# LayerNorm preparation (epsilon add and mean negation) for the two attention-side norms moved from GpSimd to ScalarE

A Trainium2 kernel in raw Bass, reviewed for correctness before it was run.

## The reference

~~~python
import numpy as np
import jax
import jax.numpy as jnp
def _softmax(x, axis=-1):
    return jax.nn.softmax(x, axis=axis)
def _gelu(x):
    return jax.nn.gelu(x, approximate=True)
def _silu(x):
    return jax.nn.silu(x)
def _sigmoid(x):
    return jax.nn.sigmoid(x)
def _layernorm(x, axis=-1, eps=1e-05):
    m = jnp.mean(x, axis=axis, keepdims=True)
    v = jnp.var(x, axis=axis, keepdims=True)
    return (x - m) / jnp.sqrt(v + eps)
def _scatter_add(tgt, idx, src, axis=0):
    return tgt.at[idx].add(src)
def _segment_sum(src, seg, n):
    return jax.ops.segment_sum(src, seg, n)
kernel_name = 'mk_sandwich_d1_jaxref_r8_1482c4'
def setup_inputs(seed: int=0):
    np.random.seed(seed)
    _w = jnp.asarray
    def _L0_attn_setup():
        import jax, jax.numpy as jnp
        import numpy as np
        B, N, E = (2, 256, 256)
        H, D = (16, 128)
        BASE = 10000.0
        def rope(t, offset=0):
            d = t.shape[-1]
            pos = jnp.arange(t.shape[1], dtype=jnp.float32) + offset
            inv = BASE ** (-jnp.arange(0, d, 2, dtype=jnp.float32) / d)
            ang = pos[:, None] * inv[None, :]
            cos = jnp.cos(ang)[None, :, None, :]
            sin = jnp.sin(ang)[None, :, None, :]
            t1, t2 = (t[..., :d // 2], t[..., d // 2:])
            return jnp.concatenate([t1 * cos - t2 * sin, t2 * cos + t1 * sin], axis=-1)
        key = jax.random.key(seed)
        ks = jax.random.split(key, 6)
        s = lambda k, shape, fan: jax.random.normal(k, shape, jnp.float32) / np.sqrt(fan)
        return {'x': jax.random.normal(ks[0], (B, N, E), jnp.float32), 'Wq': s(ks[1], (H * D, E), E), 'Wkv': s(ks[2], (2 * D, E), E), 'Wkvh': s(ks[3], (2 * H, E), E), 'Wg': s(ks[4], (2 * H, E), E), 'Wout': s(ks[5], (E, H * D), H * D)}
    _L0_attn_in = _L0_attn_setup()
    def _L0_ffn_setup():
        import jax, jax.numpy as jnp
        import numpy as np
        GROUP_SIZE = 64
        def ternary_quant(w_fp32, g=GROUP_SIZE):
            w = w_fp32.astype(jnp.bfloat16)
            w_g = w.reshape(-1, g)
            scale = jnp.clip(jnp.mean(jnp.abs(w_g), axis=-1, keepdims=True), 1e-08, None)
            q = jnp.clip(jnp.round(w_g / scale), -1, 1)
            w_hat = (q * scale).reshape(w.shape)
            return w + jax.lax.stop_gradient(w_hat - w)
        def rms_norm(x):
            eps = jnp.finfo(x.dtype).eps.astype(jnp.float32)
            xf = x.astype(jnp.float32)
            inv = jax.lax.rsqrt(jnp.mean(xf * xf, axis=-1, keepdims=True) + eps)
            return (xf * inv).astype(x.dtype)
        key = jax.random.key(seed)
        k1, k2, k3 = jax.random.split(key, 3)
        B, S, D = (2, 256, 256)
        H = 4 * D
        x = jax.random.normal(k1, (B, S, D), dtype=jnp.float32).astype(jnp.bfloat16)
        w_gate_up = jax.random.normal(k2, (2 * H, D), dtype=jnp.float32) * 0.02
        w_proj = jax.random.normal(k3, (D, H), dtype=jnp.float32) * 0.02
        return {'x': x, 'w_gate_up': w_gate_up, 'w_proj': w_proj}
    _L0_ffn_in = _L0_ffn_setup()
    _d = {'L0_attn_x': _L0_attn_in['x'], 'L0_attn_Wq': _L0_attn_in['Wq'], 'L0_attn_Wkv': _L0_attn_in['Wkv'], 'L0_attn_Wkvh': _L0_attn_in['Wkvh'], 'L0_attn_Wg': _L0_attn_in['Wg'], 'L0_attn_Wout': _L0_attn_in['Wout'], 'L0_ffn_w_gate_up': _L0_ffn_in['w_gate_up'], 'L0_ffn_w_proj': _L0_ffn_in['w_proj']}
    _x0 = _d['L0_attn_x']
    _d['L0_attn_x'] = jax.random.normal(jax.random.fold_in(jax.random.key(seed), 1), (16, 256, 256), dtype=_x0.dtype)
    del _x0
    return _d
def reference(L0_attn_x, L0_attn_Wq, L0_attn_Wkv, L0_attn_Wkvh, L0_attn_Wg, L0_attn_Wout, L0_ffn_w_gate_up, L0_ffn_w_proj):
    def _L0_attn_ref(x, Wq, Wkv, Wkvh, Wg, Wout):
        import jax, jax.numpy as jnp
        import numpy as np
        B, N, E = (2, 256, 256)
        H, D = (16, 128)
        BASE = 10000.0
        def rope(t, offset=0):
            d = t.shape[-1]
            pos = jnp.arange(t.shape[1], dtype=jnp.float32) + offset
            inv = BASE ** (-jnp.arange(0, d, 2, dtype=jnp.float32) / d)
            ang = pos[:, None] * inv[None, :]
            cos = jnp.cos(ang)[None, :, None, :]
            sin = jnp.sin(ang)[None, :, None, :]
            t1, t2 = (t[..., :d // 2], t[..., d // 2:])
            return jnp.concatenate([t1 * cos - t2 * sin, t2 * cos + t1 * sin], axis=-1)
        b, n, _ = x.shape
        q = (x @ Wq.T).reshape(b, n, H, D)
        kv = x @ Wkv.T
        kv_head = x @ Wkvh.T
        g = x @ Wg.T
        log_f = jnp.concatenate([jnp.zeros((b, 1, 2 * H), jnp.float32), jax.nn.log_sigmoid(g)], axis=1)
        log_f_cumsum = jnp.cumsum(log_f, axis=1)[:, :-1]
        kv_head = kv_head * jnp.exp(log_f_cumsum)
        kv_head = jnp.cumsum(kv_head, axis=1)
        kp, vp = (kv[..., :D], kv[..., D:])
        kh, vh = (kv_head[..., :H], kv_head[..., H:])
        k = jnp.einsum('bnd,bnh->bnhd', kp, kh)
        v = jnp.einsum('bnd,bnh->bnhd', vp, vh)
        q = rope(q)
        k = rope(k)
        scale = 1.0 / np.sqrt(D)
        scores = jnp.einsum('bnhd,bmhd->bhnm', q, k) * scale
        mask = jnp.tril(jnp.ones((n, n), bool))
        scores = jnp.where(mask[None, None], scores, -jnp.inf)
        p = jax.nn.softmax(scores, axis=-1)
        o = jnp.einsum('bhnm,bmhd->bnhd', p, v).reshape(b, n, H * D)
        return o @ Wout.T
    def _L0_ffn_ref(x, w_gate_up, w_proj):
        import jax, jax.numpy as jnp
        import numpy as np
        GROUP_SIZE = 64
        def ternary_quant(w_fp32, g=GROUP_SIZE):
            w = w_fp32.astype(jnp.bfloat16)
            w_g = w.reshape(-1, g)
            scale = jnp.clip(jnp.mean(jnp.abs(w_g), axis=-1, keepdims=True), 1e-08, None)
            q = jnp.clip(jnp.round(w_g / scale), -1, 1)
            w_hat = (q * scale).reshape(w.shape)
            return w + jax.lax.stop_gradient(w_hat - w)
        def rms_norm(x):
            eps = jnp.finfo(x.dtype).eps.astype(jnp.float32)
            xf = x.astype(jnp.float32)
            inv = jax.lax.rsqrt(jnp.mean(xf * xf, axis=-1, keepdims=True) + eps)
            return (xf * inv).astype(x.dtype)
        wq_gu = ternary_quant(w_gate_up)
        gu = jnp.einsum('bsd,hd->bsh', x, wq_gu)
        gate, up = jnp.split(gu, 2, axis=-1)
        h = jax.nn.silu(gate) * up
        hn = rms_norm(h)
        wq_p = ternary_quant(w_proj)
        return jnp.einsum('bsh,dh->bsd', hn, wq_p)
    x = L0_attn_x
    x = x + _layernorm(_L0_attn_ref(_layernorm(x, axis=-1), L0_attn_Wq, L0_attn_Wkv, L0_attn_Wkvh, L0_attn_Wg, L0_attn_Wout), axis=-1)
    x = x + _layernorm(_L0_ffn_ref(_layernorm(x, axis=-1), L0_ffn_w_gate_up, L0_ffn_w_proj), axis=-1)
    return x
_drawn_inputs = setup_inputs
def setup_inputs(seed=0):
    import zlib
    import numpy as np
    out = dict(_drawn_inputs(seed))
    spreads = {}
    factors = {}
    for name, (base, spread) in spreads.items():
        noise = np.random.default_rng([zlib.crc32(name.encode()), seed]).standard_normal(out[name].shape)
        drawn = base * np.exp(spread * noise) if base else spread * noise
        out[name] = jnp.asarray(drawn.astype(out[name].dtype))
    for name, factor in factors.items():
        out[name] = (out[name] * factor).astype(out[name].dtype)
    return out
~~~

## The kernel before

This version passed the check below.

Parts that the change does not touch are left out, as marked.

~~~python
from contextlib import ExitStack
import numpy as np
import concourse.bass as bass
from concourse import mybir
F32 = mybir.dt.float32
F32R = mybir.dt.float32r
BF16 = mybir.dt.bfloat16
ACT = mybir.ActivationFunctionType
ALU = mybir.AluOpType
AX = mybir.AxisListType
P = 128
BATCH, N, E = 16, 256, 256
H, D = 16, 128
FF = 4 * E
GROUP = 64
LN_EPS = 1e-5
RMS_EPS = float(np.finfo(np.float32).eps)
ROPE_BASE = 10000.0
NT = N // P
ET = E // P
TILES = BATCH * NT
HP = 2
PAIRS = H // HP
STEPS = BATCH * PAIRS
FT = FF // P
MASKED = -1e30
ARENA = 15360
LAG = dict(project=0, cos=0, swap=0, key=0, rope=1, score=1, softmax=2, turn=3, value=4, out=5)
DRAIN = LAG["out"] + 3
VH_STEP = 1
FRONT = dict(move=-1, turn=0, split=0, split_lo=1, keys=1, gates=2, gates_one=2, key_cos=3, key_swap=3, key_rope=4,
             decay_a=3, decay_b=4, coef=5, weigh=5, sum=5, store=6, made=5, taken=5, turned=6, values_hi=7, values_lo=7, vh=7)
AHEAD = dict(stats_a=3, stats_b=4, invert=5, norm_a=6, norm_b=6, move=7)
FIRST = dict(stats_a=0, stats_b=0, invert=0, norm_a=1, norm_b=1, turn=2, split=2, split_lo=3, keys=3, gates=4,
             gates_one=4, key_cos=5, key_swap=5, key_rope=6, decay_a=5, decay_b=6, coef=6, weigh=6, sum=6,
             store=6, values=6, values_hi=7, values_lo=7, vh_late=7)
TAIL = dict(copy=5, stats=7, invert=9, norm_a=11, norm_b=12, add=14)
TAIL_LAST = dict(copy=5, stats=6, invert=6, norm_a=7, norm_b=7, add=7)
FLAG = dict(stats=0, norm=0, turn=1, up=2, sum=3, down=3, z=3, out=4)
FDRAIN = FLAG["out"]
FLEAD = 8
UNIT0 = dict(stats=-4, invert=-3, norm_a=-2, norm_b=-1, turn=0, split=0, split_lo=1, up=PAIRS + 1, multiply=PAIRS + 2)
FSTART = PAIRS + 1
FC = 2
WSTEP = dict(cast=5, sum=6, scale=7, above=9, below=10, decide=14, sign=16, change=17, finish=18, turn=23, copy=23,
             store_chunk=23, next_load=13)
CHUNKS = 6
ROUND = 2 * PAIRS
ROWS_STEP = 1
KH_LEAD = 2
PLACE_DVE = {PAIRS - 6: 0, PAIRS - 4: 1, PAIRS - 2: 2, PAIRS: 3}
PLACE_POOL = {PAIRS: 4, PAIRS + 1: 5}
def sandwich_kernel(nc, x, wq, wkv, wkvh, wg, wout, wgu, wproj, rope, out):
    ctx = ExitStack()
    with ctx:
        def sb(name, shape, dt=F32):
            return ctx.enter_context(nc.sbuf_tensor(name, shape, dt))
        def sem(name):
            return ctx.enter_context(nc.semaphore(name))
        X = sb("X", [P, TILES, E])
# ... lines 61 to 108 left out
        T = [carve(HP, 3 * P) for _ in range(2)]
# ... lines 110 to 131 left out
        QF = 4
# ... lines 133 to 183 left out
        rows_dram = nc.dram_tensor("w_rows", [CHUNKS + 1, P, FF], F32, kind="Internal").ap()
        tern_dram = nc.dram_tensor("w_tern_t", [CHUNKS, P, FF // 2], F32, kind="Internal").ap()
        kh_dram = nc.dram_tensor("kh_rows", [BATCH, H, N], F32, kind="Internal").ap()
        psum = ctx.enter_context(nc.psum_tensor("psum", [P, 8, 512], F32))
        bank = [psum[:, i, :] for i in range(8)]
        Q_BANK, O_BANK, Y_BANK, F_BANK = bank[0], bank[5], bank[6], bank[7]
        S_BANK, PT_BANK = bank[1:3], bank[3:5]
        Z_BANK = [bank[4], bank[6]]
# ... lines 192 to 248 left out
        def pair_at(g0, s, lag):
# ... lines 250 to 252 left out
            return g, (s - lag) % PAIRS, s < lag
        def front_at(g0, s, stage):
            if g0 == 0 and FIRST.get(stage) == s:
                return PAIRS
            if g0 + 2 * PAIRS < STEPS and AHEAD.get(stage) == s:
                return g0 + 2 * PAIRS
            if 0 < g0 and g0 + PAIRS < STEPS and FRONT.get(stage) == s:
                return g0 + PAIRS
        def tail_at(g0, s, stage):
            if g0 == STEPS and TAIL_LAST[stage] == s:
                return g0 - PAIRS
# ... lines 264 to 311 left out
        LATER, LATER_STEPS = 2 + QF // 2, (4, 7, 11, 15, 17, 18)
        FIRST_BANK = S_BANK[1]
# ... lines 314 to 335 left out
        def _(sp):
# ... lines 337 to 375 left out
            def batch(g0, par, steps):
                for s in range(steps):
# ... lines 378 to 385 left out
                    if not is_first(g0, s) and not is_first(g0, s - 1):
                        spread_kh(g0, s + KH_LEAD)
                    c0 = front_at(g0, s, "move")
                    if c0 is not None:
                        sp.wait_ge(ln1_done, c0 + PAIRS)
                        at_least(sp, xt_turned, c0)
                        spread_blocks(xn, x_moved)
                    c0 = front_at(g0, s, "key_swap")
                    if c0 is not None:
                        sp.wait_ge(k_sin_done, c0 + PAIRS)
# ... lines 396 to 428 left out
            for u in range(1, 4):
                move_x2(u)
            for u in range(BATCH - 2):
                sp.wait_ge(res_done, u + 1)
                sp.dma_start(out_rows[:, u * NT:(u + 1) * NT, :], res[u % 2]).then_inc(stored[u % 2], 16)
                if u + 4 < BATCH:
                    move_x2(u + 4)
            sp.wait_ge(res_done, BATCH - 1)
            sp.dma_start(out_rows[:, TILES - 2 * NT:TILES - NT, :], res[0]).then_inc(stored[0], 16)
            for t in range(NT):
                sp.wait_ge(*((tile_done, t + 1) if t < NT - 1 else (res_done, BATCH)))
                sp.dma_start(out_rows[:, TILES - NT + t, :], res[1][:, t, :]).then_inc(stored[1], 16)
            sp.wait_ge(stored[0], 16 * BATCH // 2)
            sp.wait_ge(stored[1], 16 * BATCH // 2 + 16)
        @block.gpsimd
        def _(pool):
            nc.gpsimd.memset(minus_half[:, :], -0.5).then_inc(zeroed, 1)
            nc.gpsimd.memset(ident[:, :], 0.0).then_inc(zeroed, 1)
            nc.gpsimd.memset(ident_bf[:, :], 0.0).then_inc(zeroed, 1)
            nc.gpsimd.memset(eps[:, :], LN_EPS).then_inc(zeroed, 1)
            nc.gpsimd.memset(mask[:, :], 0.0).then_inc(zeroed, 1)
            nc.gpsimd.memset(minus_one, -1.0).then_inc(zeroed, 1)
            pool.wait_ge(zeroed, 6)
            for m in (ident, ident_bf):
                nc.gpsimd.affine_select(out=m[:, :], in_=m[:, :], compare_op=ALU.not_equal, fill=1.0, base=0,
                                        pattern=[[-1, P]], channel_multiplier=1).then_inc(consts, 1)
            masked_fill = pool.to_reg(MASKED)
            nc.gpsimd.affine_select(out=mask[:, P:2 * P], in_=mask[:, P:2 * P], compare_op=ALU.is_ge, fill=masked_fill, base=0,
                                    pattern=[[-1, P]], channel_multiplier=1).then_inc(consts, 1)
            def invert_x(c0):
                pool.wait_ge(ln1_aggr, c0 + PAIRS)
                at_least(pool, ln1_done, c0)
                nc.gpsimd.tensor_tensor(ln1_rstd, ln1_agg[:, :, 1], eps[:, 0:1].to_broadcast([P, NT]), ALU.add)\
                    .then_inc(ln1_eps, PAIRS)
                nc.gpsimd.tensor_tensor(ln1_minus, ln1_agg[:, :, 0], minus_one, ALU.mult).then_inc(ln1_neg, PAIRS)
                pool.wait_ge(ln1_eps, c0 + PAIRS)
                nc.gpsimd.tensor_tensor(ln1_rstd, ln1_rstd, minus_half[:, 0:NT], ALU.pow).then_inc(ln1_inv, PAIRS)
                pool.wait_ge(ln1_inv, c0 + PAIRS)
                pool.wait_ge(ln1_neg, c0 + PAIRS)
                nc.gpsimd.tensor_tensor(ln1_bias, ln1_minus, ln1_rstd, ALU.mult).then_inc(ln1_biased, PAIRS)
            def key_rope(c0, par):
                pool.wait_ge(k_swapped, (c0 + PAIRS) * 32 // PAIRS)
                pool.wait_ge(k_cos_done, c0 + PAIRS)
                at_least(pool, k_scaled, c0 - PAIRS)
                nc.gpsimd.tensor_tensor(keys[par], k_cos, k_swap, ALU.add).then_inc(k_ready, PAIRS)
            def invert_y(c0):
                pool.wait_ge(ln2_aggr, c0 + PAIRS)
                nc.gpsimd.tensor_tensor(ln2_rstd, ln2_agg[:, :, 1], eps[:, 0:1].to_broadcast([P, NT]), ALU.add)\
                    .then_inc(ln2_eps, PAIRS)
                nc.gpsimd.tensor_tensor(ln2_minus, ln2_agg[:, :, 0], minus_one, ALU.mult).then_inc(ln2_neg, PAIRS)
                pool.wait_ge(ln2_eps, c0 + PAIRS)
                nc.gpsimd.tensor_tensor(ln2_rstd, ln2_rstd, minus_half[:, 0:NT], ALU.pow).then_inc(ln2_inv, PAIRS)
                pool.wait_ge(ln2_inv, c0 + PAIRS)
                pool.wait_ge(ln2_neg, c0 + PAIRS)
                nc.gpsimd.tensor_tensor(ln2_bias, ln2_minus, ln2_rstd, ALU.mult).then_inc(ln2_biased, PAIRS)
            def residual(c0):
                pool.wait_ge(ln2_done, c0 + 2 * PAIRS)
                xs = x_tiles(c0)
                nc.gpsimd.tensor_tensor(xs, xs, y_norm, ALU.add).then_inc(x1_done, PAIRS)
            def queries_sin(g0, s):
                at = pair_at(g0, s, LAG["rope"])
                if at:
                    g, p, _ = at
                    swap, spread = q_swap[p % 2], sinq.unsqueeze(1).to_broadcast([P, HP, N])
                    pool.wait_ge(q_swapped, g + 1)
                    nc.gpsimd.tensor_tensor(swap, swap, spread, ALU.mult).then_inc(q_sined, 1)
            def queries_add(g0, s):
                at = pair_at(g0, s, LAG["rope"])
                if at:
                    g, p, _ = at
                    pool.wait_ge(q_sined, g + 1)
                    pool.wait_ge(q_cosined, g + 1)
                    at_least(pool, s_ready, (g - 2) * HP + HP)
                    nc.gpsimd.tensor_tensor(q_rot[p % 2], q_cos[p % 2], q_swap[p % 2], ALU.add).then_inc(q_roped, 1)
            def scale_keys(g0, par, s):
                at = pair_at(g0, s, LAG["key"])
                if at:
                    g, p, _ = at
                    if p == 0:
                        pool.wait_ge(k_ready, g0 + PAIRS)
                    pool.wait_ge(kh_in[p % 4], (g0 + p // 4 * 4) * 4 + 16)
                    at_least(pool, s_ready, (g - 2) * HP + HP)
                    if is_first(g0, g - 1):
                        pool.wait_ge(k_scaled, 1)
                    nc.gpsimd.tensor_tensor(k_head[p % 2], keys[par].unsqueeze(1).to_broadcast([P, HP, N]), kh_all[p % 4],
                                            ALU.mult).then_inc(k_scaled, 1)
            def normalise(g0, s):
                at = pair_at(g0, s, LAG["softmax"])
                if at:
# ... lines 518 to 520 left out
                    pool.wait_ge(p_inv, g + 1)
                    nc.gpsimd.tensor_tensor(tb, tb, r.unsqueeze(3).to_broadcast([P, HP, 3, P]), ALU.mult).then_inc(p_ready, 1)
            def weights_scale(g0, s):
                c0 = chunk_at(g0, s, "scale")
                if c0 is not None:
                    pool.wait_ge(wt_summed, chunks_done(c0))
                    nc.gpsimd.tensor_scalar(w_scale, w_sums, 1.0 / GROUP, 1e-8, ALU.mult, ALU.max).then_inc(wt_scaled, ROUND)
                    nc.gpsimd.tensor_scalar(w_half, w_sums, 0.5 / GROUP, 0.5e-8, ALU.mult, ALU.max)\
                        .then_inc(wt_scaled, ROUND)
                    nc.gpsimd.tensor_scalar(w_below, w_sums, -0.5 / GROUP, -0.5e-8, ALU.mult, ALU.min)\
                        .then_inc(wt_scaled, ROUND)
            def split_hidden(u, i, c):
# ... lines 533 to 536 left out
            def invert_x2(u):
                pool.wait_ge(x2_aggr, u * 2 * NT + 2 * NT)
                at_least(pool, x2_norm, u * NT)
                nc.gpsimd.tensor_tensor(x2_rstd, x2_agg[:, :, 1], eps[:, :].to_broadcast([P, NT]), ALU.add)\
                    .then_inc(x2_eps, 1)
                nc.gpsimd.tensor_tensor(x2_minus, x2_agg[:, :, 0], minus_one, ALU.mult).then_inc(x2_neg, 1)
                pool.wait_ge(x2_eps, u + 1)
                nc.gpsimd.tensor_tensor(x2_rstd, x2_rstd, minus_half[:, 0:NT], ALU.pow).then_inc(x2_inv, 1)
                pool.wait_ge(x2_neg, u + 1)
                pool.wait_ge(x2_inv, u + 1)
                nc.gpsimd.tensor_tensor(x2_bias, x2_minus, x2_rstd, ALU.mult).then_inc(x2_biased, 1)
            def invert_z(u, i):
                pool.wait_ge(z_floored, u + 1)
                pool.wait_ge(z_aggr, u * 2 * NT + 2 * NT)
                at_least(pool, z_norm, u * NT)
                nc.gpsimd.tensor_tensor(z_rstd, z_agg[:, :, 1], z_floor[i], ALU.add).then_inc(z_eps, 1)
                nc.gpsimd.tensor_tensor(z_minus, z_agg[:, :, 0], minus_one, ALU.mult).then_inc(z_neg, 1)
                pool.wait_ge(z_eps, u + 1)
                nc.gpsimd.tensor_tensor(z_rstd, z_rstd, minus_half[:, 0:NT], ALU.pow).then_inc(z_inv, 1)
                pool.wait_ge(z_neg, u + 1)
                pool.wait_ge(z_inv, u + 1)
                nc.gpsimd.tensor_tensor(z_bias, z_minus, z_rstd, ALU.mult).then_inc(z_biased, 1)
            def add_x(u, i):
                pool.wait_ge(z_norm, u * NT + NT)
                at_least(pool, stored[i], (u - i) * 8)
                if isinstance(u, int) and u == BATCH - 2:
                    pool.wait_ge(h_summed, BATCH)
                nc.gpsimd.tensor_tensor(res[i], zn[i], x_batch(u), ALU.add).then_inc(res_done, 1)
            def place_down(g0, s):
                c = place_at(g0, s, PLACE_POOL)
# ... lines 567 to 636 left out
        def _(pe):
# ... lines 638 to 670 left out
            def turn_x(c0, par):
                at_least(pe, vh_copied, c0)
                if c0 == 0:
                    for t in range(NT):
                        pe.wait_ge(ln1_done, (t + 1) * (PAIRS // NT))
                        for k in range(ET):
                            last = nc.tensor.transpose(FIRST_BANK[:, k * N + t * P:k * N + (t + 1) * P],
                                                       xn[:, t, k * P:(k + 1) * P], ident[:, :])
                    last.then_inc(xt_turned, PAIRS)
                    return
                pe.wait_ge(ln1_done, c0 + PAIRS)
                for k in range(ET):
                    for t in range(NT):
# ... lines 684 to 903 left out
            def batch(g0, par, steps):
                for s in range(steps):
# ... lines 906 to 915 left out
                    if is_first(g0, s - VH_STEP):
                        turn_vh(0, 0)
                    c0 = front_at(g0, s, "vh_late")
                    if c0 is not None:
                        turn_vh(c0, 1 - par)
                    c0 = front_at(g0, s, "keys")
                    if c0 is not None:
                        project_keys(c0, 1 - par)
# ... lines 924 to 930 left out
                    if is_first(g0, s):
                        pe.wait_ge(q_swapped, 1)
                        keep_busy(Q_BANK, 3)
                        spread_first()
                    c0 = front_at(g0, s, "turn")
                    if c0 == PAIRS:
                        turn_x(c0, 1 - par)
                    c0 = front_at(g0, s, "values")
                    if c0 is not None:
                        project_values(c0, 1 - par)
                    c0 = front_at(g0, s, "made")
                    if c0 is not None:
                        make_values(c0, 1 - par)
                    c0 = front_at(g0, s, "turned")
                    if c0 is not None:
                        turn_values(c0, 1 - par)
                    if first_unit_at(g0, s, "turn"):
                        turn_x2(0, 0)
                    project_out(g0, par, s)
                    if first_unit_at(g0, s, "up"):
                        up(0, 0, 0)
                    early_unit_step(g0, s, step)
            pe.wait_ge(consts, 3)
            keep_busy(F_BANK, 9)
            turn_weight(0)
            keep_busy(F_BANK, 2)
            turn_weight(1)
            keep_busy(F_BANK, 3)
            turn_x(0, 0)
            turn_weight(2)
            first_keys()
            over_batches(pe, batch)
            over_units(pe, step)
        @block.scalar
        def _(act):
            def weight_hi(i):
                what, hi, _, b, _ = turns[i]
                o, view = turn_target(what, hi)
                act.wait_ge(w_turned, i + 1)
                nc.scalar.activation(o, view(bank[b]), ACT.Copy).then_inc(w_hi_done, 1)
            def norm_x(c0, tiles):
                xs = x_tiles(c0)
                act.wait_ge(ln1_biased, c0 + PAIRS)
                at_least(act, xt_turned, c0)
                for t in tiles:
                    o, i_ = (xn[:, t, :], xs[:, t, :]) if c0 < 2 * PAIRS else (by_rows(xn, t), by_blocks(xs[:, t, :]))
                    nc.scalar.activation(o, i_, ACT.Identity, bias=ln1_bias[:, t:t + 1],
                                         scale=ln1_rstd[:, t:t + 1]).then_inc(ln1_done, PAIRS // NT)
            def norm_y(c0, tiles):
                act.wait_ge(ln2_biased, c0 + PAIRS)
                act.wait_ge(x1_done, c0 + PAIRS)
                for t in tiles:
                    nc.scalar.activation(y_norm[:, t, :], y_sb[:, t, :], ACT.Identity, bias=ln2_bias[:, t:t + 1],
                                         scale=ln2_rstd[:, t:t + 1]).then_inc(ln2_done, PAIRS // NT)
            def split_x(c0, par):
                act.wait_ge(xt_turned, c0 + PAIRS)
                at_least(act, q_ready, c0 - PAIRS)
                nc.scalar.activation(xt_hi[par][:, :, :].rearrange("p k n -> p (k n)"), F_BANK if c0 else FIRST_BANK, ACT.Copy)\
                    .then_inc(xt_hi_done, PAIRS)
            def swap_first_keys():
                act.wait_ge(k_sin_done, PAIRS)
                nc.scalar.activation(k_swap[0:D // 2, :], k_turned[D // 2:D, :], ACT.Copy).then_inc(k_swapped, 16)
                nc.scalar.activation(k_swap[D // 2:D, :], k_turned[0:D // 2, :], ACT.Copy).then_inc(k_swapped, 16)
            def gates(c0):
                act.wait_ge(kg_ready, c0 + PAIRS)
                nc.scalar.activation(F_BANK[2 * H:4 * H, N:2 * N], F_BANK[2 * H:4 * H, N:2 * N], ACT.Exp, scale=-1.0)\
                    .then_inc(gate_exp, PAIRS)
            def values_hi(c0, par):
                act.wait_ge(v_ready, c0 + PAIRS)
                at_least(act, o_ready, c0 - PAIRS)
                nc.scalar.activation(vals_hi[par][:, :, :].rearrange("p t d -> p (t d)"),
                                     (F_BANK if c0 else FIRST_BANK)[:, 0:N], ACT.Copy)\
                    .then_inc(v_hi_done, PAIRS)
            def take_values(c0):
                act.wait_ge(v_made, c0 - PAIRS)
                at_least(act, v_ready, c0)
                nc.scalar.activation(v_flat, F_BANK[:, 0:N], ACT.Copy).then_inc(v_taken, PAIRS)
            def copy_y(c0):
                act.wait_ge(y_added, c0 + PAIRS)
                act.wait_ge(ln2_done, c0 + PAIRS)
                nc.scalar.activation(y_sb.rearrange("p t e -> p (t e)"), Y_BANK, ACT.Copy).then_inc(y_copied, PAIRS)
            def swap(g0, s):
                at = pair_at(g0, s, LAG["swap"])
                if at:
# ... lines 1015 to 1018 left out
                    flat = q_swap[p % 2].rearrange("p h n -> p (h n)")
                    nc.scalar.activation(flat[0:half, :], Q_BANK[half:D, :], ACT.Copy)
                    nc.scalar.activation(flat[half:D, :], Q_BANK[0:half, :], ACT.Copy).then_inc(q_swapped, 1)
            def exponent(g0, s):
                at = pair_at(g0, s, LAG["softmax"])
                if at:
# ... lines 1025 to 1027 left out
                    for j in range(HP):
                        act.wait_ge(s_max, head_count(g, j))
                        nc.scalar.activation(tb[:, j, 0:2 * P], tb[:, j, 0:2 * P], ACT.Exp, scale=-1.0,
                                             bias=nmax[p % 4][:, 2 * j:2 * j + 1], accum_out=rsum[p % 4][:, 2 * j:2 * j + 1])
                        nc.scalar.activation(tb[:, j, 2 * P:3 * P], tb[:, j, 2 * P:3 * P], ACT.Exp, scale=-1.0,
                                             bias=nmax[p % 4][:, 2 * j + 1:2 * j + 2],
                                             accum_out=rsum[p % 4][:, 2 * j + 1:2 * j + 2]).then_inc(p_exp, 1)
            def split_pt(g0, par, s):
                at = pair_at(g0, s, LAG["turn"])
                if at:
# ... lines 1038 to 1042 left out
                    for j in range(HP):
                        h, b = H + p * HP + j, PT_BANK[j]
                        act.wait_ge(pt_ready, head_count(g, j))
                        nc.scalar.activation(pt_hi[p % 2][:, j * N:(j + 1) * N], b[:, 0:N], ACT.Copy, scale=vh[:, 0, h:h + 1])
                        nc.scalar.activation(pt_hi[p % 2][:, HP * N + j * P:HP * N + (j + 1) * P], b[:, N:N + P], ACT.Copy,
                                             scale=vh[:, 1, h:h + 1]).then_inc(pt_hi_done, 1)
            def split_o(g0, s):
                at = pair_at(g0, s, LAG["value"])
                if at:
                    g, p, _ = at
                    act.wait_ge(o_ready, g + 1)
                    at_least(act, y_added, g - 1)
                    nc.scalar.activation(o_hi[p % 2].rearrange("p h n -> p (h n)"), O_BANK, ACT.Copy).then_inc(o_hi_done, 1)
            def weights_cast(g0, s):
                c0 = chunk_at(g0, s, "cast")
                if c0 is not None:
                    act.wait_ge(wt_in, chunks_done(c0))
                    at_least(act, wt_done, chunks_done(c0) - ROUND)
                    nc.scalar.activation(w_bf, w_stage, ACT.Copy).then_inc(wt_cast, ROUND)
            def weights_copy(g0, s):
                c0 = chunk_at(g0, s, "copy")
                if c0 is not None:
                    act.wait_ge(wt_turned, chunks_done(c0))
                    nc.scalar.activation(w_turned_bf.bitcast(BF16), F_BANK.bitcast(BF16), ACT.Copy).then_inc(wt_copied, ROUND)
            def first_silu(g0, s):
                if isinstance(g0, int) and g0 + s == STEPS + 1:
                    nc.scalar.activation(small3[:, 50:51], minus_one[:, 0:1], ACT.Silu)
            def activate(u, i, c):
                act.wait_ge(gate_ready, u * (FT // FC) + (c + 1))
                at_least(act, h_ready, u * (FT // FC) + (c - 1))
                nc.scalar.activation(sig[c % 2], bank[c % 2 * 2], ACT.Silu).then_inc(gate_silu, 1)
            def high_hidden(u, i, c):
                tiles = slice(c * FC, (c + 1) * FC)
                act.wait_ge(h_ready, u * (FT // FC) + (c + 1))
                at_least(act, z_ready, u - 1)
                nc.scalar.activation(ht_hi[i][:, tiles, :], hid[i][:, tiles, :], ACT.Copy).then_inc(ht_hi_done, 1)
            def square_hidden(u, i, c):
                tiles = slice(c * FC, (c + 1) * FC)
# ... lines 1081 to 1083 left out
            def norm_x2(u, i, tiles=range(NT)):
# ... lines 1085 to 1088 left out
                for t in tiles:
                    o, i_ = x2_rows(u, i)[:, t, :], x_batch(u)[:, t, :]
                    if u > 0:
                        o, i_ = by_rows(x2_rows(u, i), t), by_blocks(i_)
                    nc.scalar.activation(o, i_, ACT.Identity, bias=x2_bias[:, t:t + 1],
                                         scale=x2_rstd[:, t:t + 1]).then_inc(x2_norm, 1)
            def norm_z(u, i):
                act.wait_ge(z_biased, u + 1)
                at_least(act, res_done, u - 1)
                for t in range(NT):
                    nc.scalar.activation(zn[i][:, t, :], Z_BANK[i][:, t * E:(t + 1) * E], ACT.Identity, bias=z_bias[:, t:t + 1],
                                         scale=z_rstd[:, t:t + 1]).then_inc(z_norm, 1)
            def split_x2(u, i):
                act.wait_ge(x2_turned, u + 1)
                if u == 0:
                    act.wait_ge(q_ready, STEPS - PAIRS)
                at_least(act, up_ready, (u - 1) * (FT // FC))
                nc.scalar.activation(x2_hi[i][:, :, :].rearrange("p k n -> p (k n)"), F_BANK, ACT.Copy)\
                    .then_inc(x2_hi_done, 1)
            def step(u0, s):
# ... lines 1109 to 1111 left out
                at = unit_at(u0, s, FLAG["up"])
                if at:
                    if at[0] > 0:
                        activate(*at, 0)
                    high_hidden(*at, 0)
                    activate(*at, 1)
                at = unit_at(u0, s, FLAG["up"])
                if at:
                    high_hidden(*at, 1)
                    square_hidden(*at, 0)
                    square_hidden(*at, 1)
                at = unit_at(u0, s, FLAG["turn"])
                if at and at[0] > 0:
                    split_x2(*at)
                at = unit_at(u0, s, FLAG["up"])
                if at:
                    activate(*at, 2)
                    high_hidden(*at, 2)
                    activate(*at, 3)
                    square_hidden(*at, 2)
                at = unit_at(u0, s, FLAG["norm"])
                if at and at[0] > 0:
                    norm_x2(*at)
                at = unit_at(u0, s, FLAG["up"])
                if at:
                    high_hidden(*at, 3)
                    square_hidden(*at, 3)
            def batch(g0, par, steps):
                for s in range(steps):
                    exponent(g0, s)
                    first_silu(g0, s)
                    c0 = front_at(g0, s, "gates")
                    if c0 is not None:
                        gates(c0)
                    c0 = tail_at(g0, s, "copy")
                    if c0 is not None:
                        copy_y(c0)
                    c0 = front_at(g0, s, "values_hi")
                    if c0 is not None:
                        values_hi(c0, 1 - par)
                    if g0 < STEPS:
                        split_o(g0, s)
                    split_pt(g0, par, s)
                    if g0 == STEPS:
                        split_o(g0, s)
                    swap(g0, s)
                    if not is_first(g0, s) and not is_first(g0, s - 1):
                        for i in later_turns(g0, s):
                            weight_hi(i)
                    c0 = front_at(g0, s, "split")
                    if c0 is not None:
                        split_x(c0, 1 - par)
                    for t, stage in enumerate(("norm_a", "norm_b")):
                        c0 = tail_at(g0, s, stage)
                        if c0 is not None:
                            norm_y(c0, (t,))
                        c0 = front_at(g0, s, stage)
                        if c0 is not None:
                            norm_x(c0, (t,))
                    c0 = front_at(g0, s, "taken")
                    if c0 is not None:
                        take_values(c0)
                    weights_cast(g0, s)
                    for t, stage in enumerate(("norm_a", "norm_b")):
                        if first_unit_at(g0, s, stage):
                            norm_x2(0, 0, (t,))
                    if first_unit_at(g0, s, "split"):
                        split_x2(0, 0)
                    if first_unit_at(g0, s, "up"):
                        activate(0, 0, 0)
                    early_unit_step(g0, s, step)
                    if is_first(g0, s):
                        weight_hi(3)
                        values_hi(0, 0)
                    if is_first(g0, s) or is_first(g0, s - 1):
                        for i in later_turns(g0, s):
                            weight_hi(i)
                    weights_copy(g0, s)
            weight_hi(0)
            norm_x(0, range(NT))
            weight_hi(1)
            split_x(0, 0)
            weight_hi(2)
            gates(0)
            swap_first_keys()
            over_batches(act, batch)
            over_units(act, step)
        @block.vector
        def _(dve):
            nc.vector.memset(whg_hi[:, :, 4 * H:P].bitcast(F32), 0.0).then_inc(ln2_done, PAIRS)
            nc.vector.memset(whg_lo[:, :, 4 * H:P].bitcast(F32), 0.0).then_inc(x1_done, PAIRS)
            nc.vector.memset(small[:, 94:96], 0.0).then_inc(kh_in[0], 16)
            nc.vector.memset(ones[:, :], 1.0).then_inc(wt_copied, ROUND)
            nc.vector.memset(gate_mark, 0.0).then_inc(wt_stored, 16)
            def weight_lo(i):
                what, hi, lo, b, _ = turns[i]
                o, view = turn_target(what, lo)
                dve.wait_ge(w_hi_done, i + 1)
                nc.vector.tensor_tensor(o, view(bank[b]), turn_target(what, hi)[0].bitcast(F32), ALU.subtract)\
                    .then_inc(w_lo_done, 1)
            def stats_x(c0, tiles):
                xs = x_tiles(c0)
                if c0 == 2 * PAIRS:
                    dve.wait_ge(x_half, 16)
                if c0 == STEPS // 2:
                    dve.wait_ge(x_rest, 16)
                for t in tiles:
                    nc.vector.bn_stats(ln1_stat[:, t, :], xs[:, t, :]).then_inc(ln1_stats, PAIRS // NT)
            def gather_x(c0):
                dve.wait_ge(ln1_stats, c0 + PAIRS)
                for t in range(NT):
                    nc.vector.bn_aggr(ln1_agg[:, t, :], ln1_stat[:, t, :]).then_inc(ln1_aggr, PAIRS // NT)
            def turn_x(c0):
                dve.wait_ge(x_moved, (c0 // PAIRS - 1) * 64)
# ... lines 1226 to 1236 left out
            def keys_cos(c0):
                dve.wait_ge(gate_exp, c0 + PAIRS)
                at_least(dve, k_ready, c0)
                nc.vector.tensor_tensor(k_cos, F_BANK[:, 0:N], cosk, ALU.mult).then_inc(k_cos_done, PAIRS)
            def keys_sin(c0):
                dve.wait_ge(gate_exp, c0 + PAIRS)
                at_least(dve, k_swapped, c0 * 32 // PAIRS)
                nc.vector.tensor_tensor(k_turned, F_BANK[:, 0:N], sink, ALU.mult).then_inc(k_sin_done, PAIRS)
            def gates_one(c0):
                dve.wait_ge(gate_exp, c0 + PAIRS)
                at_least(dve, decay_done, c0)
                nc.vector.tensor_scalar(gate_e[rows, :], F_BANK[2 * H:4 * H, N:2 * N], 1.0, None, ALU.add)\
                    .then_inc(gate_one, PAIRS)
            def decay_rows(c0):
# ... lines 1251 to 1258 left out
            def coefs(c0):
                dve.wait_ge(decay_done, c0 + PAIRS)
                nc.vector.tensor_tensor_scan(coef[rows, :], ones[2 * H:4 * H, :].to_broadcast([2 * H, N]),
                                             decay_rows(c0), 1.0, ALU.mult, ALU.mult).then_inc(coef_done, PAIRS)
            def weigh_kv(c0):
                dve.wait_ge(coef_done, c0 + PAIRS)
                nc.vector.tensor_tensor(F_BANK[rows, N + 1:2 * N], F_BANK[rows, N + 1:2 * N], coef[rows, 0:N - 1], ALU.mult)\
                    .then_inc(kvw_done, PAIRS)
            def sum_kv(c0, par):
# ... lines 1268 to 1288 left out
            def gather_y(c0):
                dve.wait_ge(ln2_stats, c0 + PAIRS)
                for t in range(NT):
                    nc.vector.bn_aggr(ln2_agg[:, t, :], ln2_stat[:, t, :]).then_inc(ln2_aggr, PAIRS // NT)
            def scale_first():
                dve.wait_ge(kh_spread, 1)
# ... lines 1295 to 1297 left out
            def queries_cos(g0, s):
                at = pair_at(g0, s, LAG["cos"])
                if at:
# ... lines 1301 to 1303 left out
                    nc.vector.tensor_tensor(q_cos[p % 2], heads(Q_BANK, N), cosq.unsqueeze(1).to_broadcast([P, HP, N]),
                                            ALU.mult).then_inc(q_cosined, 1)
            def maxima(g0, s, j):
                at = pair_at(g0, s, LAG["score"])
# ... lines 1308 to 1383 left out
            def weights_finish(g0, s):
                c0 = chunk_at(g0, s, "finish")
                if c0 is not None:
                    dve.wait_ge(wt_changed, chunks_done(c0))
                    nc.vector.tensor_tensor(w_tern, w_bf, w_signs, ALU.add).then_inc(wt_done, ROUND)
            def place_up(g0, s):
                c = place_at(g0, s, PLACE_DVE)
# ... lines 1391 to 1396 left out
            def multiply(u, i, c):
# ... lines 1398 to 1402 left out
                nc.vector.tensor_tensor(hid[i][:, tiles, :].rearrange("p f n -> p (f n)"), sig[c % 2], bank[c % 2 * 2 + 1],
                                        ALU.mult).then_inc(h_ready, 1)
            def split_last(u, i, c):
                tiles = slice(c * FC, (c + 1) * FC)
# ... lines 1407 to 1409 left out
            def add_squares(u, i, c):
                a, b = (squares[i][:, k * FC:(k + 1) * FC, :] for k in (0, c))
                dve.wait_ge(h_squared, u * (FT // FC) + (c + 1))
                at_least(dve, h_added, u * 3 + (c - 1))
                nc.vector.tensor_tensor(a, a, b, ALU.add).then_inc(h_added, 1)
            def fold_squares(u, i):
                a, b = (squares[i][:, k, :] for k in range(FC))
                dve.wait_ge(h_added, u * 3 + 3)
                nc.vector.tensor_tensor(a, a, b, ALU.add).then_inc(h_summed, 1)
            def stats_x2(u):
                dve.wait_ge(x1_done, u * PAIRS + 2 * PAIRS)
# ... lines 1421 to 1426 left out
            def sum_floor(u, i):
                dve.wait_ge(sum_ready, u + 1)
                at_least(dve, z_eps, u - 1)
                nc.vector.tensor_reduce(z_square, heads(O_BANK[:, 0:NT * P], P), AX.X, ALU.add).then_inc(z_squares, 1)
                dve.wait_ge(z_squares, u + 1)
                nc.vector.tensor_scalar(z_floor[i], z_square, LN_EPS / FF, LN_EPS * RMS_EPS, ALU.mult, ALU.add)\
# ... lines 1433 to 1615 left out
_INS = ["L0_attn_x", "L0_attn_Wq", "L0_attn_Wkv", "L0_attn_Wkvh", "L0_attn_Wg", "L0_attn_Wout", "L0_ffn_w_gate_up",
        "L0_ffn_w_proj"]
def kernel(**inputs):
# ... lines 1619 to 1623 left out
    args = [nc.dram_tensor(name, a.shape, F32, kind="ExternalInput").ap() for name, a in arrays.items()]
    out = nc.dram_tensor("out", (BATCH, N, E), F32, kind="ExternalOutput").ap()
# ... lines 1626 to 1628 left out
~~~

## The change

The change takes work off GpSimd. For the input norm and the attention-output norm, ScalarE now computes `variance + eps` and `-mean` in the new helpers `prepare_x` and `prepare_y`. GpSimd keeps only the power and the bias product. The existing semaphores `ln1_eps`, `ln1_neg`, `ln2_eps` and `ln2_neg` carry the handover, and the new calls sit at the existing `invert` steps, with one call at the head of ScalarE's prologue for batch 0.

~~~diff
--- before.py
+++ after.py
@@ -455,13 +455,8 @@
             masked_fill = pool.to_reg(MASKED)
             nc.gpsimd.affine_select(out=mask[:, P:2 * P], in_=mask[:, P:2 * P], compare_op=ALU.is_ge, fill=masked_fill, base=0,
                                     pattern=[[-1, P]], channel_multiplier=1).then_inc(consts, 1)
             def invert_x(c0):
-                pool.wait_ge(ln1_aggr, c0 + PAIRS)
-                at_least(pool, ln1_done, c0)
-                nc.gpsimd.tensor_tensor(ln1_rstd, ln1_agg[:, :, 1], eps[:, 0:1].to_broadcast([P, NT]), ALU.add)\
-                    .then_inc(ln1_eps, PAIRS)
-                nc.gpsimd.tensor_tensor(ln1_minus, ln1_agg[:, :, 0], minus_one, ALU.mult).then_inc(ln1_neg, PAIRS)
                 pool.wait_ge(ln1_eps, c0 + PAIRS)
                 nc.gpsimd.tensor_tensor(ln1_rstd, ln1_rstd, minus_half[:, 0:NT], ALU.pow).then_inc(ln1_inv, PAIRS)
                 pool.wait_ge(ln1_inv, c0 + PAIRS)
                 pool.wait_ge(ln1_neg, c0 + PAIRS)
@@ -471,12 +466,8 @@
                 pool.wait_ge(k_cos_done, c0 + PAIRS)
                 at_least(pool, k_scaled, c0 - PAIRS)
                 nc.gpsimd.tensor_tensor(keys[par], k_cos, k_swap, ALU.add).then_inc(k_ready, PAIRS)
             def invert_y(c0):
-                pool.wait_ge(ln2_aggr, c0 + PAIRS)
-                nc.gpsimd.tensor_tensor(ln2_rstd, ln2_agg[:, :, 1], eps[:, 0:1].to_broadcast([P, NT]), ALU.add)\
-                    .then_inc(ln2_eps, PAIRS)
-                nc.gpsimd.tensor_tensor(ln2_minus, ln2_agg[:, :, 0], minus_one, ALU.mult).then_inc(ln2_neg, PAIRS)
                 pool.wait_ge(ln2_eps, c0 + PAIRS)
                 nc.gpsimd.tensor_tensor(ln2_rstd, ln2_rstd, minus_half[:, 0:NT], ALU.pow).then_inc(ln2_inv, PAIRS)
                 pool.wait_ge(ln2_inv, c0 + PAIRS)
                 pool.wait_ge(ln2_neg, c0 + PAIRS)
@@ -967,16 +958,26 @@
                 what, hi, _, b, _ = turns[i]
                 o, view = turn_target(what, hi)
                 act.wait_ge(w_turned, i + 1)
                 nc.scalar.activation(o, view(bank[b]), ACT.Copy).then_inc(w_hi_done, 1)
+            def prepare_x(c0):
+                act.wait_ge(ln1_aggr, c0 + PAIRS)
+                at_least(act, ln1_done, c0)
+                nc.scalar.activation(ln1_rstd, ln1_agg[:, :, 1], ACT.Identity, bias=eps[:, 0:1]).then_inc(ln1_eps, PAIRS)
+                nc.scalar.activation(ln1_minus, ln1_agg[:, :, 0], ACT.Copy, scale=-1.0).then_inc(ln1_neg, PAIRS)
             def norm_x(c0, tiles):
                 xs = x_tiles(c0)
                 act.wait_ge(ln1_biased, c0 + PAIRS)
                 at_least(act, xt_turned, c0)
                 for t in tiles:
                     o, i_ = (xn[:, t, :], xs[:, t, :]) if c0 < 2 * PAIRS else (by_rows(xn, t), by_blocks(xs[:, t, :]))
                     nc.scalar.activation(o, i_, ACT.Identity, bias=ln1_bias[:, t:t + 1],
                                          scale=ln1_rstd[:, t:t + 1]).then_inc(ln1_done, PAIRS // NT)
+            def prepare_y(c0):
+                act.wait_ge(ln2_aggr, c0 + PAIRS)
+                at_least(act, ln2_done, c0 + PAIRS)
+                nc.scalar.activation(ln2_rstd, ln2_agg[:, :, 1], ACT.Identity, bias=eps[:, 0:1]).then_inc(ln2_eps, PAIRS)
+                nc.scalar.activation(ln2_minus, ln2_agg[:, :, 0], ACT.Copy, scale=-1.0).then_inc(ln2_neg, PAIRS)
             def norm_y(c0, tiles):
                 act.wait_ge(ln2_biased, c0 + PAIRS)
                 act.wait_ge(x1_done, c0 + PAIRS)
                 for t in tiles:
@@ -1138,8 +1139,14 @@
                     square_hidden(*at, 3)
             def batch(g0, par, steps):
                 for s in range(steps):
                     exponent(g0, s)
+                    c0 = front_at(g0, s, "invert")
+                    if c0 is not None and c0 > PAIRS:
+                        prepare_x(c0)
+                    c0 = tail_at(g0, s, "invert")
+                    if c0 is not None:
+                        prepare_y(c0)
                     first_silu(g0, s)
                     c0 = front_at(g0, s, "gates")
                     if c0 is not None:
                         gates(c0)
@@ -1160,8 +1167,10 @@
                             weight_hi(i)
                     c0 = front_at(g0, s, "split")
                     if c0 is not None:
                         split_x(c0, 1 - par)
+                    if front_at(g0, s, "invert") == PAIRS:
+                        prepare_x(PAIRS)
                     for t, stage in enumerate(("norm_a", "norm_b")):
                         c0 = tail_at(g0, s, stage)
                         if c0 is not None:
                             norm_y(c0, (t,))
@@ -1186,8 +1195,9 @@
                     if is_first(g0, s) or is_first(g0, s - 1):
                         for i in later_turns(g0, s):
                             weight_hi(i)
                     weights_copy(g0, s)
+            prepare_x(0)
             weight_hi(0)
             norm_x(0, range(NT))
             weight_hi(1)
             split_x(0, 0)
~~~

## The check

The check is the build for the chip, then a run in the instruction-level simulator with its race detector on. The run must end, and the outputs must be finite and agree with the reference within bounds. The ways it can end:

A. it passes
B. a data race: two accesses to the same memory (SBUF, PSUM or DRAM) that nothing orders, a PSUM bank conflict among them
C. a semaphore race: a wait that different increments can meet, or an increment or clear that is not ordered with a wait and can change what the wait sees
D. deadlock or hang: instructions wait on each other for ever, whether the build finds the cycle, the simulator stops, or the run times out
E. NaN or inf turns up in an output or on the way
F. wrong values: finite, but they differ from the reference by more than the check allows
G. a read of memory that was never written or still holds another tile's data, or an access out of bounds
H. the build refuses the kernel: no space, an operand or instruction that the hardware rules do not allow, or a check of the builder such as low-precision accumulation
I. the chip stops the program with an error

## The review, before the run

**Constant `eps` (least trusted).** GpSimd writes it: `nc.gpsimd.memset(eps[:, :], LN_EPS).then_inc(zeroed, 1)`. In the shown code its readers were GpSimd instructions after `pool.wait_ge(zeroed, 6)`. ScalarE now reads it through `bias=eps[:, 0:1]`.

The first such read is `prepare_x(0)`, placed before `weight_hi(0)`, so it is ScalarE's first instruction. Its waits are `act.wait_ge(ln1_aggr, c0 + PAIRS)`, which is 8, and `at_least(act, ln1_done, c0)` with c0 = 0, which asks for nothing. No wait on `zeroed` or `consts` appears at the head of the ScalarE block.

`ln1_aggr` comes from VectorE's `bn_aggr`. That follows `bn_stats` on X, which follows a DMA. VectorE's visible opening is five memsets of its own, with no wait on GpSimd.

The route from GpSimd to ScalarE is `zeroed`, then `consts`, then PE's `pe.wait_ge(consts, 3)`, then `w_turned`, then `weight_hi(0)`. That route now arrives one call too late. The old order started with `weight_hi(0)`, and its `norm_x` also waited for `ln1_biased` from GpSimd.

In time the memset very likely finishes before the input load and the statistics, so the values should be right. Elapsed time is not an ordering, however. Only a GpSimd-derived wait in VectorE's omitted prologue, ahead of `gather_x(0)`, would close this. Nothing shown needs one there.

**`ln1_rstd`, `ln1_minus`.** ScalarE writes them and GpSimd waits `ln1_eps` and `ln1_neg` at c0+8 before use. Each gains 8 per batch from one instruction, so the counts match. Before the next overwrite, ScalarE has waited `ln1_biased` in `norm_x` and also waits `ln1_done` at c0. The old readers are finished. Safe.

**`ln2_rstd`, `ln2_minus`.** `ln2_done` starts at 8 from the VectorE memset and gains 8 per batch from `norm_y`. It therefore equals c0+8 just before batch c0, and `at_least(act, ln2_done, c0 + PAIRS)` is met without waiting for its own batch. Safe.

**`ln1_agg`, `ln2_agg` reuse.** The reader moved to ScalarE, but its completion still feeds `ln1_neg` and `ln1_eps`, then `ln1_biased`, then the norm. Later VectorE writes keep the old chain.

**Later reads of `eps`.** After `weight_hi(0)`, ScalarE has inherited GpSimd's memsets through PE. `prepare_x(8)` onward and every `prepare_y` are ordered.

**Trip coverage.** Batch 0 is prepared in the prologue. Batch 1 uses `front_at(g0, s, "invert") == PAIRS` at g0=0, s=0. The rest use AHEAD step 5 with `c0 > PAIRS`. No batch is prepared twice or skipped. Comparisons of this kind on `c0` and `g0` already exist.

**Deadlock.** ScalarE now blocks on VectorE where GpSimd used to.
- Prologue: this needs `gather_x(0)` before `weight_lo(0)` on VectorE, because `weight_lo(0)` waits for the later `weight_hi(0)`.
- Step 0: `gather_x(8)` must not follow anything that needs `weight_hi(3)`.
- Drain step 6: `gather_y` must not follow unit work that needs the same ScalarE step.

These VectorE orders are omitted. The separate placement of batch 1 suggests that they were considered. Some risk remains.

**Numerics and build.** `Identity` with scale 1 and an eps bias gives the same fp32 sum, and `Copy` with scale -1.0 is an exact negation. Shapes are [P, NT] on both sides. The Trainium skill's "ScalarE: Activation LUTs" page describes the affine as one fused multiply-add and places cheap functions such as copy and identity in every table set, so no accuracy or table concern arises.

Chances: A 0.19, B 0.65, C 0.02, D 0.09, E 0.01, F 0.01, G 0.02, H 0.01, I 0.00.

Forecast: B

## The result

The version failed with a data race.

~~~text
RaceCondition: Single-core race (core 0)
READ(eps) without proper synchronization with prior op WRITE(eps) which is Pool instruction #8, but this READ is only synchronized with Pool instructions through #4.
Prior Instruction I-677 :  PL Memset out=[dt.float32@eps_set:[[1, 128], [1, 1]]] mode=Const constant=925353388  update:S[zeroed]++1
Current Instruction I-11893 : ACT Activation out=[dt.float32@arena_set+11328:[[15360, 128], [1, 2]]] in=[dt.float32@arena_set+11325:[[15360, 128], [2, 2]], dt.float32@eps_set:[[1, 128], [1, 1]], 1, 0] func=ActivationFunctionType.Identity  update:S[ln1_eps]+=8
~~~

## The repair

A later version passed the same check. Against the failing version:

~~~diff
--- before.py
+++ after.py
@@ -450,18 +450,24 @@
             nc.gpsimd.memset(minus_one, -1.0).then_inc(zeroed, 1)
             pool.wait_ge(zeroed, 6)
             for m in (ident, ident_bf):
                 nc.gpsimd.affine_select(out=m[:, :], in_=m[:, :], compare_op=ALU.not_equal, fill=1.0, base=0,
                                         pattern=[[-1, P]], channel_multiplier=1).then_inc(consts, 1)
             masked_fill = pool.to_reg(MASKED)
             nc.gpsimd.affine_select(out=mask[:, P:2 * P], in_=mask[:, P:2 * P], compare_op=ALU.is_ge, fill=masked_fill, base=0,
                                     pattern=[[-1, P]], channel_multiplier=1).then_inc(consts, 1)
             def invert_x(c0):
+                if c0 <= PAIRS:
+                    pool.wait_ge(ln1_aggr, c0 + PAIRS)
+                    at_least(pool, ln1_done, c0)
+                    nc.gpsimd.tensor_tensor(ln1_rstd, ln1_agg[:, :, 1], eps[:, 0:1].to_broadcast([P, NT]), ALU.add)\
+                        .then_inc(ln1_eps, PAIRS)
+                    nc.gpsimd.tensor_tensor(ln1_minus, ln1_agg[:, :, 0], minus_one, ALU.mult).then_inc(ln1_neg, PAIRS)
                 pool.wait_ge(ln1_eps, c0 + PAIRS)
                 nc.gpsimd.tensor_tensor(ln1_rstd, ln1_rstd, minus_half[:, 0:NT], ALU.pow).then_inc(ln1_inv, PAIRS)
                 pool.wait_ge(ln1_inv, c0 + PAIRS)
                 pool.wait_ge(ln1_neg, c0 + PAIRS)
                 nc.gpsimd.tensor_tensor(ln1_bias, ln1_minus, ln1_rstd, ALU.mult).then_inc(ln1_biased, PAIRS)
             def key_rope(c0, par):
                 pool.wait_ge(k_swapped, (c0 + PAIRS) * 32 // PAIRS)
                 pool.wait_ge(k_cos_done, c0 + PAIRS)
                 at_least(pool, k_scaled, c0 - PAIRS)
@@ -1162,20 +1168,18 @@
                     if g0 == STEPS:
                         split_o(g0, s)
                     swap(g0, s)
                     if not is_first(g0, s) and not is_first(g0, s - 1):
                         for i in later_turns(g0, s):
                             weight_hi(i)
                     c0 = front_at(g0, s, "split")
                     if c0 is not None:
                         split_x(c0, 1 - par)
-                    if front_at(g0, s, "invert") == PAIRS:
-                        prepare_x(PAIRS)
                     for t, stage in enumerate(("norm_a", "norm_b")):
                         c0 = tail_at(g0, s, stage)
                         if c0 is not None:
                             norm_y(c0, (t,))
                         c0 = front_at(g0, s, stage)
                         if c0 is not None:
                             norm_x(c0, (t,))
                     c0 = front_at(g0, s, "taken")
                     if c0 is not None:
@@ -1190,19 +1194,18 @@
                         activate(0, 0, 0)
                     early_unit_step(g0, s, step)
                     if is_first(g0, s):
                         weight_hi(3)
                         values_hi(0, 0)
                     if is_first(g0, s) or is_first(g0, s - 1):
                         for i in later_turns(g0, s):
                             weight_hi(i)
                     weights_copy(g0, s)
-            prepare_x(0)
             weight_hi(0)
             norm_x(0, range(NT))
             weight_hi(1)
             split_x(0, 0)
             weight_hi(2)
             gates(0)
             swap_first_keys()
             over_batches(act, batch)
             over_units(act, step)
~~~

## Which parts matter

Each of these was run through the same check:

- only the part of the repair at lines 459 to 459 (from `pool.wait_ge(ln1_eps, c0 + PAIRS)`) of the failing version: failed with a data race, as before
- only the part of the repair at lines 1171 to 1172 (from `if front_at(g0, s, "invert") == PAIRS:`) of the failing version: failed with a data race, as before
- only the part of the repair at lines 1199 to 1199 (from `prepare_x(0)`) of the failing version: deadlocked ("DeadlockException: Deadlock detected! / simulate(): machine quiescent with 22 timeline(s) still parked — deadlock: /   core 0 I-11894: parked on SemWait { wait: SyncWait { sync_type: semaphore, id: 119, ant_name: Some("ln1_biased"), wait_mode: sem_ge_imm, wait_value: Some(8), wait_reg: None }, receive_overhead_ns: 4 }")
- the repair without its part at lines 459 to 459 (from `pool.wait_ge(ln1_eps, c0 + PAIRS)`) of the failing version: deadlocked ("DeadlockException: Deadlock detected! / simulate(): machine quiescent with 22 timeline(s) still parked — deadlock: /   core 0 I-11894: parked on SemWait { wait: SyncWait { sync_type: semaphore, id: 119, ant_name: Some("ln1_biased"), wait_mode: sem_ge_imm, wait_value: Some(8), wait_reg: None }, receive_overhead_ns: 4 }")
- the repair without its part at lines 1171 to 1172 (from `if front_at(g0, s, "invert") == PAIRS:`) of the failing version: deadlocked ("DeadlockException: Deadlock detected! / simulate(): machine quiescent with 6 timeline(s) still parked — deadlock: /   core 0 I-11919: parked on SemWait { wait: SyncWait { sync_type: semaphore, id: 116, ant_name: Some("ln1_aggr"), wait_mode: sem_ge_imm, wait_value: Some(16), wait_reg: None }, receive_overhead_ns: 4 }")
- the repair without its part at lines 1199 to 1199 (from `prepare_x(0)`) of the failing version: failed with a data race, as before

## Why

**The fault.** `prepare_x(0)` is the first call in ScalarE's prologue, ahead of `weight_hi(0)`. It reads the constant through `bias=eps[:, 0:1]`. GpSimd writes that constant with `nc.gpsimd.memset(eps[:, :], LN_EPS).then_inc(zeroed, 1)`.

Before the change, the reads of `eps` that were moved ran on GpSimd itself, after `pool.wait_ge(zeroed, 6)`. On ScalarE the read waits only for `ln1_aggr` to reach 8. With c0 = 0, `at_least(act, ln1_done, c0)` asks for nothing. `ln1_aggr` is raised by VectorE's `bn_aggr`, which says nothing about GpSimd's memset.

The path that does order ScalarE behind the memset runs `zeroed`, `consts`, `pe.wait_ge(consts, 3)`, `w_turned`, and then the wait in `weight_hi(0)`. That wait stands one call after the read.

**The message.** It names exactly this pair. The write is the Pool memset with constant 925353388, the bit pattern of 1e-5. The read is an ACT `Identity` with `eps_set` as its bias, a two-element output and the update `S[ln1_eps]+=8`. The memset is Pool instruction #8, and the read is ordered with Pool only through #4. By which path it is ordered with #4 is not shown.

**The repair.** Deleting `prepare_x(0)` removes the race. The repair without that deletion failed with the race as before. The GpSimd part alone, and the `prepare_x(PAIRS)` deletion alone, also left it.

The deletion alone deadlocks. In ScalarE's order, `norm_x(0)` waits for `ln1_biased` at 8, and any later `prepare_x` stands after it. In GpSimd's `invert_x(0)`, the wait for `ln1_eps` at 8 stands before the multiply that raises `ln1_biased`. With `prepare_x(0)` gone, nothing raises `ln1_eps` ahead of that wait. So ScalarE waits for GpSimd, and GpSimd waits for an increment that ScalarE can issue only later. The block under `if c0 <= PAIRS:` supplies the increment from GpSimd. The repair without this block stopped at the same wait.

This is a cure, not a silencing. For c0 = 0 and 8 the `eps` read is back on GpSimd behind `pool.wait_ge(zeroed, 6)`. ScalarE's first `eps` read is then `prepare_x(16)`, at step 5 of the batch with g0 = 0. By then ScalarE has passed `weight_hi(0)` and the GpSimd-raised `ln1_biased`.

**A second fault.** The deletion of `prepare_x(PAIRS)` has nothing to do with the race. With that call kept and the rest of the repair applied, the run deadlocked on `ln1_aggr` at 16, the value that `prepare_x(8)` waits for.

In ScalarE's step 0 that call stands before `weight_hi(3)` and `values_hi(0, 0)`. A likely cycle is that VectorE needs one of those before its `gather_x(8)`. VectorE's order there is left out, and the message does not name the parked engine, so this is an inference. That variant also prepared batch 1 on both engines, so it is not the failing version exactly. It is still likely that the failing version would have deadlocked there once the race was gone.

`prepare_y` and `prepare_x` for c0 > 8 stay in the passing version, and the check found no fault in them.

**Not settled.** Adding a ScalarE wait on `consts` before `prepare_x(0)` should order the `eps` read. It was not run, and the second fault may well have stopped it.

## On a chip

The missing order is real on a chip: the Trainium skill's architecture overview says engines run in parallel, synchronise only through semaphores, and that unsynced access to shared memory is a hazard. If ScalarE read first, it would add whatever SBUF held to the variance; the code suggests that the memset normally finishes well before the input load and statistics, so the result would usually be right, and no run shows a wrong value. The likely step-0 deadlock would hang a chip as well, if the cycle is as inferred.

## The review in hindsight

The review was right in both letter and cause. The deciding step was to follow the constant rather than the data: "`prepare_x(0)`, placed before `weight_hi(0)`, so it is ScalarE's first instruction". It then listed that call's waits with numbers and found that the `consts` route "now arrives one call too late". It also declined to accept elapsed time as an ordering. Its claim that later `eps` reads are ordered fits the repair, which keeps `prepare_x(16)` onward and every `prepare_y` on ScalarE and passes; `prepare_x(8)` was moved back, so no passing run tests that one.

There is one real flaw, in the deadlock paragraph. The review named a condition that fits the later deadlock: "Step 0: `gather_x(8)` must not follow anything that needs `weight_hi(3)`." It then eased the worry with "The separate placement of batch 1 suggests that they were considered." That treats a special case as evidence of safety, when it closes nothing. The run that kept this call beside the rest of the repair deadlocked on `ln1_aggr` at 16. The VectorE lines that would have settled it are left out, so the step should have stayed open with more weight. The race was reported first, so the forecast was unaffected.

## What to carry to other kernels

When an instruction moves to another engine, list every operand it reads, constants included, and find for each a semaphore path from its writer to the new engine that comes before the first use. A wait that orders the main data input does not by itself order a bias constant set up by a third engine. Check the first trips separately, because a prologue call can stand ahead of the wait that covers all later ones. Also check that the new engine's blocking wait does not stand before work that the producer needs: the partial repair that kept `prepare_x(PAIRS)` stopped on `ln1_aggr` at 16, probably for this reason. Check too that every count waited for is still raised in time: the two other deadlocked partial repairs had deleted `prepare_x(0)` with nothing in its place to raise `ln1_eps` for `invert_x(0)`.
